# A change to a kernel

A Trainium2 kernel in raw Bass. Each change is traced through the code before it is run; then its result is given, and at the end why.

## The inputs

From the reference program:

~~~python
kernel_name = 'mk_xattn_ffn_d1_seqx_r2_db2d44'
~~~

The reference program's inputs, by name, type and shape:

~~~text
x: float32 [32, 512, 512]
ctx_1024: float32 [32, 512, 512]
L0_xattn_Wq: float32 [512, 512]
L0_xattn_bq: float32 [512]
L0_xattn_Wk: float32 [512, 512]
L0_xattn_bk: float32 [512]
L0_xattn_Wv: float32 [512, 512]
L0_xattn_bv: float32 [512]
L0_ffn_gate_weight: float32 [8, 512]
L0_ffn_ln_gamma: float32 [512]
L0_ffn_ln_beta: float32 [512]
L0_ffn_wi: float32 [8, 512, 2048]
L0_ffn_wo: float32 [8, 2048, 512]
L0_ffn_conf_w1: float32 [256, 512]
L0_ffn_conf_b1: float32 [256]
L0_ffn_conf_w2: float32 [1, 256]
L0_ffn_conf_b2: float32 [1]
L0_ffn_comp_w: float32 [1, 512]
L0_ffn_comp_b: float32 [1]
~~~

## The kernel

This version passes the check below. Parts that the changes do not touch are left out, as marked.

~~~python
import concourse.bass as bass
import numpy as np
from concourse import mybir
from contextlib import ExitStack
P = 128
BATCH, SEQ, DIM = 32, 512, 512
ROWT = SEQ // P
CB = DIM // P
EXPERTS, INNER = 8, 2048
CAPACITY = 2 * (4 * 1024) // EXPERTS
SLOTS = EXPERTS * CAPACITY
META = 8
ROW = DIM + META
# ... lines 14 to 18 left out
ISTEPS = INNER // P
# ... lines 20 to 56 left out
class Chain:
    def __init__(self, engine, sem, per):
        self.engine, self.sem, self.per = engine, sem, per
    def begin(self, round_, done=0):
        self.base, self.n = round_ * self.per, done
    def step(self, ins):
        self.n += 1
        ins.then_inc(self.sem, 1)
        return self.n
    def wait(self, n=None):
        self.engine.wait_ge(self.sem, self.base + (self.n if n is None else n))
    def end(self):
        assert self.n == self.per, (self.n, self.per)
def wait(engine, sem, value):
    if not isinstance(value, int) or value > 0:
        engine.wait_ge(sem, value)
def xattn_moe_kernel(nc, x, ctx_in, wq, wk, wv, bq, bk, bv, gate, gamma, beta, wi, wo, out):
    f32, f32r, bf16 = mybir.dt.float32, mybir.dt.float32r, mybir.dt.bfloat16
    i32, u32 = mybir.dt.int32, mybir.dt.uint32
# ... lines 76 to 86 left out
    slots = nc.dram_tensor("slots", [SLOTS, ROW], f32, kind="Internal").ap()
    outer = ExitStack()
    with outer:
        def sem(name):
            return outer.enter_context(nc.semaphore(name))
        eye = outer.enter_context(nc.sbuf_tensor("eye", [P, P], f32))
        gam, bet = (outer.enter_context(nc.sbuf_tensor(n, [P, CB], f32)) for n in ("gam", "bet"))
        w_raw = [outer.enter_context(nc.sbuf_tensor(f"w_raw{i}", [P, 2, 1024], f32)) for i in (0, 1)]
        raw_in = [sem(f"raw_in{i}") for i in (0, 1)]
        with ExitStack() as mem:
            def sb(name, shape, dt=f32):
                return mem.enter_context(nc.sbuf_tensor(name, shape, dt))
            def pb(name, shape):
                return mem.enter_context(nc.psum_tensor(name, shape, f32))
# ... lines 101 to 108 left out
            token = sb("token", [P, ROWT])
            iota8 = sb("iota8", [P, ROWT, EXPERTS])
            gate_t = sb("gate_t", [P, CB, EXPERTS])
# ... lines 112 to 117 stand in the diff
            bias16 = sb("bias16", [16, 3, 4, 8])
            running = sb("running", [P, EXPERTS])
# ... lines 120 to 126 left out
            def residual(b):
                return c_fold[:].rearrange("p a t n -> p (a t) n") if last_sequence(b) else x_res[:]
            re_buf = [sb(f"re{i}", [P, DIM]) for i in (0, 1)]
            s1, s2 = ([sb(f"{n}_{i}", [P, 2, 4, P]) for i in (0, 1)] for n in ("s1", "s2"))
            tri32, ones32 = s2[0][:, 0, 0], s2[0][:, 0, 1]
# ... lines 132 to 135 left out
            real_in = sb("real_in", [16, 3, 2, 4, 8])
            real_t = sb("real_t", [16, 2, 4, 4, 8])
# ... lines 138 to 146 stand in the diff
            st = [sb(f"st{i}", [P, ROWT]) for i in range(11)]
            q_scale, q_bias = sb("q_scale", [P, ROWT]), sb("q_bias", [P, ROWT])
            tt = [sb(f"tt{i}", [P, ROWT]) for i in range(6)]
            logit, over, e_over, cand, picked = (sb(n, [P, ROWT, EXPERTS]) for n in ("logit", "over", "e_over", "cand", "picked"))
            onehot = sb("onehot", [P, ROWT, EXPERTS], bf16)
            top = sb("top", [P, ROWT])
            first = sb("first", [P, ROWT])
            denom = sb("denom", [P, ROWT])
            rank = sb("rank", [P, ROWT])
            far = sb("far", [P, ROWT])
            slot_f = sb("slot_f", [P, ROWT])
            slot_i = sb("slot_i", [P, ROWT], i32)
            pair = [pb(f"pair{i}", [P, 2, 512]) for i in (0, 1)]
            xt_ps = [pb(f"xt_ps{i}", [P, 512]) for i in (0, 1)]
            even_ps, odd_ps = pb("even_ps", [P, 512]), pb("odd_ps", [P, 512])
            SETUP_DMAS = 15
# ... lines 163 to 166 left out
            setup_v = sem("setup_v")
# ... lines 168 to 170 left out
            slots_clear = sem("slots_clear")
            x_loaded, c_loaded, res_loaded = sem("x_loaded"), sem("c_loaded"), sem("res_loaded")
            last_res_loaded = sem("last_res_loaded")
            real_left, real_back = sem("real_left"), sem("real_back")
            real_loaded, real_stored = sem("real_loaded"), sem("real_stored")
            base_stored, scattered = sem("base_stored"), sem("scattered")
            sums1 = sem("sums1")
            stat1 = sem("stat1")
            q_ready = sem("q_ready")
            qf_ready, cf_ready = sem("qf_ready"), sem("cf_ready")
            f1_mm, f1_ev = sem("f1_mm"), sem("f1_ev")
            f2_mm, re_ready, conv = sem("f2_mm"), sem("re_ready"), sem("conv")
# ... lines 183 to 194 stand in the diff
            with nc.Block() as block:
                @block.sync
                def _(sp):
# ... lines 198 to 203 left out
                    def batch(b, back, ahead):
# ... lines 205 to 265 left out
                    with sp.Fori(1, BATCH - 2) as b:
                        batch(b, True, True)
                    batch(BATCH - 2, True, False)
                    batch(BATCH - 1, True, False)
                    sp.wait_ge(qf_ready, BATCH * 2)
                    sp.wait_ge(cf_ready, BATCH * 2)
                    for k in range(2):
                        load_weights(sp, w_raw, raw_in, wi, wo, 0, k)
                    store(BATCH - 1)
                    sp.wait_ge(base_stored, 16 * BATCH)
                    sp.wait_ge(scattered, 64 * BATCH)
                @block.tensor
                def _(pe):
                    pe.wait_ge(fwd_in, 16)
                    def dft(b, folded, ready, first_unit):
                        pe.wait_ge(ready, b * 2 + 2)
                        for u in range(4):
# ... lines 283 to 287 left out
                            for eo in range(2):
                                for t in range(2):
                                    last = nc.tensor.matmul(ps[:, eo * 256:eo * 256 + 256],
# ... lines 291 to 293 left out
                    def project(b, k, slots=(0, 1)):
# ... lines 295 to 303 left out
                        for s in slots:
                            for c in range(CB):
                                for n, (spec, w) in enumerate(terms):
                                    last = nc.tensor.matmul(pair[k % 2][:, s, :],
# ... lines 308 to 312 left out
                    def inverse(b, t):
                        if t == 0:
                            pe.wait_ge(ham, b * HAM + HAM_O)
                            pe.wait_ge(real_stored, b * 16 + 16)
                            wait(pe, route, b * ROUTE)
                        for tile, ps in ((0, even_ps), (1, odd_ps)):
                            if t:
                                pe.wait_ge(unfold, b * UNF + (2 if tile == 0 else 4))
                            for s in range(2):
                                last = nc.tensor.matmul(ps[:], inv[:, tile, s, t * P:(t + 1) * P],
# ... lines 323 to 337 stand in the diff
                        if t == 0:
                            pe.wait_ge(unfold, b * UNF + UNF)
                        for c in range(CB):
                            last = nc.tensor.matmul(even_ps[:, t * EXPERTS:(t + 1) * EXPERTS], x_tok_t[t % 2][:, c, :],
# ... lines 342 to 348 stand in the diff
                                last = nc.tensor.matmul(o, ones[:], onehot[:, u, :], start=(u == 0),
# ... lines 350 to 352 left out
                        last.then_inc(rank_mm, 1)
# ... lines 354 to 356 left out
                    project(0, 0)
# ... lines 358 to 408 stand in the diff
                        act.wait_ge(consts_in, 16 * SETUP_DMAS)
                        for n in range(2):
                            nc.scalar.activation(kv_raw[:, n], kv_raw[:, n], ACT.Copy, scale=memory_scale()).then_inc(scaled, 1)
# ... lines 412 to 414 left out
                    def row_sum(b, t, src, into, ready, read, sums, unused):
                        if t == 0:
                            act.wait_ge(*ready)
                            wait(act, *read)
                        if t > 1:
                            act.wait_ge(sums, b * SUMS + t - 1)
                        nc.scalar.activation(unused[t % 2][:], src[:, t, 0:DIM], ACT.Copy,
                                             accum_out=into[:, t:t + 1]).then_inc(sums, 1)
                    def square_sum(b, t, src, neg, into, mean, sums, unused):
                        if t == 0:
                            act.wait_ge(*mean)
                        act.wait_ge(sums, b * SUMS + 4 + t - 1)
                        nc.scalar.activation(unused[t % 2][:], src[:, t, 0:DIM], ACT.Square, bias=neg[:, t:t + 1],
                                             accum_out=into[:, t:t + 1]).then_inc(sums, 1)
                    def sum_x(b, t):
# ... lines 430 to 443 stand in the diff
                            nc.scalar.activation(q_rows[:, t, :], x_in[:, t, :], ACT.Identity, bias=q_bias[:, t:t + 1],
                                                 scale=q_scale[:, t:t + 1]).then_inc(q_ready, 1)
                    def spectra(b, spec, first_unit, free, between):
                        for u in range(4):
                            act.wait_ge(f1_mm, b * 8 + first_unit + u + 1)
# ... lines 449 to 456 stand in the diff
                        nc.scalar.activation(c_high[:], c_spec[:], ACT.Copy).then_inc(c_split, 1)
                    def real_parts(b, k):
                        tile, which = PROJ[k]
                        act.wait_ge(f2_mm, b * 6 + k + 1)
                        if k == 0:
                            wait(act, real_loaded, b * 16)
                        if tile == 0:
# ... lines 464 to 482 stand in the diff
                            if t < 2:
                                wait(act, logit_mm, b * 4)
                            else:
                                act.wait_ge(logit_mm, b * 4 + t - 1)
# ... lines 487 to 499 stand in the diff
                    q_of(0)
# ... lines 501 to 548 stand in the diff
                    s1c = Chain(pool, stat1, STAT1)
                    s2c = Chain(pool, stat2, STAT2)
                    rc = Chain(pool, real_step, REAL)
                    ts, tv = nc.gpsimd.tensor_scalar, nc.gpsimd.tensor_tensor
# ... lines 553 to 559 stand in the diff
                    def mean_of(c, b, sums, total, neg):
                        pool.wait_ge(sums, b * SUMS + 4)
                        c.begin(b)
                        c.step(tv(neg[:], total[:], k["minus_inv_dim"], ALU.mult))
                    def stats1(b):
                        c = s1c
                        pool.wait_ge(sums1, b * SUMS + SUMS)
# ... lines 567 to 578 left out
                        for _ in range(MAP_STEPS):
                            c.step(tv(u, s, k["r_map"], ALU.mult))
                            c.step(tv(v, k["one"], s, ALU.subtract)); c.wait()
                            c.step(tv(s, u, v, ALU.mult)); c.wait()
                        c.step(tv(s, s, k["strength"], ALU.mult)); c.wait()
                        c.step(tv(s, s, k["rest"], ALU.add)); c.wait()
                        c.step(tv(rs, s, pos[:], ALU.mult)); c.wait()
# ... lines 586 to 597 stand in the diff
                        c.step(tv(rstd, a, k["minus_half"], ALU.pow)); c.wait()
                        c.step(tv(r2, rstd, rstd, ALU.mult)); c.wait()
                        c.step(tv(v2, var, r2, ALU.mult)); c.wait()
                        c.step(tv(v2, v2, k["eps"], ALU.add)); c.wait()
                        c.step(tv(n2, v2, k["minus_half"], ALU.pow)); c.wait()
                        c.step(tv(a2, rstd, n2, ALU.mult))
                        c.step(tv(s1_, rstd, k["one"], ALU.add)); c.wait()
# ... lines 605 to 607 left out
                    def real_bins(b):
# ... lines 609 to 614 left out
                        for which, to in ((1, real_u), (2, real_p)):
# ... lines 616 to 632 left out
                            c.step(tv(real_v[:], real_t[:, :, 0], real_t[:, :, 1], ALU.add))
                            c.step(tv(real_t[:, :, 2], real_t[:, :, 2], real_t[:, :, 3], ALU.add)); c.wait()
                            c.step(tv(to[:], real_v[:], real_t[:, :, 2], ALU.add))
                            if which == 1:
# ... lines 637 to 662 stand in the diff
                        mean_of(s2c, b, sums2, sum2, neg2)
                    mean1(0)
                    stats1(0)
# ... lines 666 to 686 stand in the diff
                        wait(dve, f1_mm, users)
                        for eo, op in ((0, ALU.add), (1, ALU.subtract)):
                            v.tensor_tensor(dst[:, eo], src[:, 0:2], src[:, 2:4], op).then_inc(ready, 1)
# ... lines 690 to 693 left out
                    def context_low(b):
                        dve.wait_ge(c_split, b * 2 + 1)
                        v.tensor_tensor(c_low[:], c_spec[:], c_high[:].bitcast(f32), ALU.subtract).then_inc(c_split, 1)
# ... lines 697 to 709 left out
                    for n, (high, low) in enumerate(((w_kh, w_kl), (w_vh, w_vl))):
                        v.tensor_tensor(low[:], kv_raw[:, n], high[:].bitcast(f32), ALU.subtract).then_inc(w_split, 1)
                    dve.wait_ge(w_split, 2)
                    context_low(0)
# ... lines 714 to 719 stand in the diff
                        dve.wait_ge(re_ready, b * 6 + k + 1)
                        tile, which = PROJ[k]
                        dst = s1[tile] if which == 0 else s2[which - 1]
                        re = re_buf[k % 2][:].rearrange("p (h l e) -> p h l e", h=2, l=2)
                        im = pair[k % 2][:, 1, :].rearrange("p (h l e) -> p h l e", h=2, l=2)
                        a_b, d_c = dst[:, :, 0:2, :], down(dst, 3)
                        wy_re, xz_re, wy_im, xz_im = re[:, :, 0], re[:, :, 1], im[:, :, 0], im[:, :, 1]
                        v.tensor_tensor(a_b[:, 0], wy_re, xz_im, ALU.subtract).then_inc(conv, 1)
                        v.tensor_tensor(a_b[:, 1], xz_re, wy_im, ALU.add).then_inc(conv, 1)
                        v.tensor_tensor(d_c[0], wy_re, xz_im, ALU.add).then_inc(conv, 1)
                        v.tensor_tensor(d_c[1], wy_im, xz_re, ALU.subtract).then_inc(conv, 1)
# ... lines 731 to 739 left out
                    def hamilton(b, k, between=None):
                        products(b, k)
                        if between:
                            between()
                        sums(b, k)
# ... lines 745 to 762 left out
                    def back_to_parts(b, tile):
                        hc.wait()
                        r = r_spec[:, tile].rearrange("p s (h l) e -> p s h l e", h=2)
                        s = s1[tile]
                        d_c = down(s, 3)
                        both = bass.AP(d_c[0].tensor, d_c[0].offset, [list(d_c[0].ap[0]), [4 * P, 2], [-P, 2], [1, P]])
# ... lines 769 to 784 stand in the diff
                        dve.wait_ge(inv_mm, b * 4 + 2 * t + 2)
                        uc.wait(n)
                        uc.step(v.tensor_tensor(lo, lo, odd_ps[:], ALU.add))
# ... lines 788 to 810 stand in the diff
                        ro.step(v.tensor_tensor(running[:], running[:], odd_ps[:, ROWT * EXPERTS:(ROWT + 1) * EXPERTS], ALU.add))
                        ro.step(v.tensor_tensor(picked[:], cand[:], onehot[:], ALU.mult)); ro.wait()
                        ro.step(v.tensor_reduce(rank[:], picked[:], AX.X, ALU.add)); ro.wait()
                        ro.step(v.tensor_scalar(far[:], rank[:], float(CAPACITY), float(SKIPPED), ALU.is_ge, ALU.mult))
                        ro.step(v.scalar_tensor_tensor(slot_f[:], first[:], float(CAPACITY), rank[:], ALU.mult, ALU.add)); ro.wait()
                        ro.step(v.scalar_tensor_tensor(slot_i[:], slot_f[:], float(CAPACITY * EXPERTS), far[:], ALU.add, ALU.add))
                        ro.wait()
# ... lines 818 to 867 stand in the diff
    sp.dma_start(raw[:, 0].rearrange("p (c n) -> p c n", c=CB),
                 wi[bass.ds(e, 1), :, k * 256:(k + 1) * 256].rearrange("a (c p) n -> p (a c) n", p=P)
                 ).then_inc(raw_in[k % 2], 16)
    sp.dma_start(raw[:, 1].rearrange("p (c n) -> p c n", c=2),
                 wo[bass.ds(e, 1), k * 256:(k + 1) * 256, :].rearrange("a (c p) n -> p (a c) n", p=P)
                 ).then_inc(raw_in[k % 2], 16)
def experts(nc, outer, slots, eye, gam, bet, w_raw, raw_in, wi, wo, out):
    f32, f32r, u32 = mybir.dt.float32, mybir.dt.float32r, mybir.dt.uint32
    ALU, ACT = mybir.AluOpType, mybir.ActivationFunctionType
    def sem(name):
        return outer.enter_context(nc.semaphore(name))
    with ExitStack() as mem:
        def sb(name, shape, dt=f32):
            return mem.enter_context(nc.sbuf_tensor(name, shape, dt))
        def pb(name, shape):
            return mem.enter_context(nc.psum_tensor(name, shape, f32))
# ... lines 884 to 908 left out
        with nc.Block() as block:
# ... lines 910 to 957 left out
            def _(pe):
                def turn(e, g, c):
                    n = group(e, g)
                    pe.wait_ge(normed_ready, n * GT + GT)
                    wait(pe, tv_ready, n * CB + c - 1)
                    for t in range(GT):
                        last = nc.tensor.transpose(tr_ps[c % 2][:, t * P:(t + 1) * P], normed[:, t, c * P:(c + 1) * P], eye[:])
                    last.then_inc(tr_mm, 1)
# ... lines 966 to 1038 left out
                def residual(e, g):
                    n = group(e, g)
                    wait(act, mixed_ready, n * GT)
                    for t in range(GT):
                        nc.scalar.activation(res[:, t, :], got[g][:, t, 0:DIM], ACT.Identity,
                                             bias=got[g][:, t, DIM + 5:DIM + 6],
                                             scale=got[g][:, t, DIM + 4:DIM + 5]).then_inc(res_ready, 1)
# ... lines 1046 to 1146 left out
~~~

## The check

Each version is built for the chip and then run in the instruction-level simulator with its race detector on. The run must end, and the outputs must be finite and agree with the reference within bounds. A version can fail by a data race, a semaphore race, a deadlock, NaN or inf, wrong values, a read of memory that it has not written, or a refusal by the build. The simulator fills memory that was never written with NaN and refuses most reads of bytes that still belong to an earlier tile.

## Change 1, to the kernel above

~~~diff
--- before.py
+++ after.py
@@ -112,6 +112,7 @@
             gate_b = sb("gate_b", [P, CB, EXPERTS])
             gate_g = sb("gate_g", [P, CB, EXPERTS])
             gate_c = sb("gate_c", [P, EXPERTS])
+            gate_m = sb("gate_m", [P, EXPERTS])
             values = dict(minus_half=-0.5, half=0.5, minus_one=-1.0, zero=0.0, one=1.0, eps=EPS, dim=float(DIM), seq=float(SEQ),
                           inv_dim=1.0 / DIM, minus_inv_dim=-1.0 / DIM, inv_e=float(np.exp(-1.0)), r_map=R_MAP, strength=0.1, rest=1.0 - 0.1 * 0.5)
             const = {n: sb(n, [P, ROWT]) for n in values}
@@ -138,9 +139,8 @@
             real_u = sb("real_u", [16, 2, 4, 8])
             real_v = sb("real_v", [16, 2, 4, 8])
             real_p = sb("real_p", [16, 2, 4, 8])
-            rows = sb("rows", [P, ROWT, ROW])
-            x_tok = sb("x_tok", [P, ROWT, DIM])
-            empty = x_tok[:].rearrange("p t n -> p (t n)")[:, 0:ROW].rearrange("p (o n) -> p o n", o=1)
+            rows = [sb(f"rows{i}", [P, ROWT, ROW]) for i in (0, 1)]
+            empty = rows[1][:, 0:1, :]
             x_tok_t = [sb(f"x_tok_t{i}", [P, CB, P]) for i in (0, 1)]
             sum1, sum2, square1, square2, neg1, neg2 = (sb(n, [P, ROWT]) for n in ("sum1", "sum2", "square1", "square2", "neg1", "neg2"))
             unused = [[sb(f"unused{i}{j}", [P, DIM], bf16) for j in (0, 1)] for i in (0, 1)]
@@ -183,12 +183,14 @@
             ham = sem("ham")
             inv_mm, unfold = sem("inv_mm"), sem("unfold")
             sums2, stat2 = sem("sums2"), sem("stat2")
-            tok_ready, base_ready = sem("tok_ready"), sem("base_ready")
+            base_ready = sem("base_ready")
             g_mm, g_ev, logit_mm = sem("g_mm"), sem("g_ev"), sem("logit_mm")
             route, exp_done, rank_mm = sem("route"), sem("exp_done"), sem("rank_mm")
             real_step = sem("real_step")
-            SUMS, STAT1, STAT2, CONV, HAM, UNF, ROUTE, REAL = 8, 46, 12, 24, 54, 8, 16, 27
+            SUMS, STAT1, STAT2, CONV, HAM, UNF, ROUTE, REAL = 8, 46, 12, 24, 54, 8, 17, 27
             HAM_E, HAM_O = 27, 54
+            SETUP = 14
+            TILE_DONE = (3, 7, 4, 8)
             PROJ = [(0, 0), (0, 1), (0, 2), (1, 0), (1, 1), (1, 2)]
             def seq(v, b):
                 return v[bass.ds(b, 1), :, :].rearrange("a (t p) n -> p (a t) n", p=P)
@@ -323,15 +325,15 @@
                                                         r_spec[:, tile, s].rearrange("p c e -> p (c e)"),
                                                         start=(s == 0), stop=(s == 1))
                             last.then_inc(inv_mm, 1)
-                    def turn(b, t, f1_done):
-                        pe.wait_ge(tok_ready, b * 4 + t + 1)
+                    def turn(b, p, t, f1_done):
+                        pe.wait_ge(unfold, b * UNF + TILE_DONE[t])
                         if t < 2:
                             pe.wait_ge(f1_ev, f1_done)
                         else:
                             pe.wait_ge(g_ev, b * 4 + t - 1)
                         for c in range(CB):
                             last = nc.tensor.transpose(xt_ps[t % 2][:, c * P:(c + 1) * P],
-                                                       x_tok[:, t, c * P:(c + 1) * P], eye[:])
+                                                       rows[p][:, t, c * P:(c + 1) * P], eye[:])
                         last.then_inc(g_mm, 1)
                     def logits(b, t):
                         pe.wait_ge(g_ev, b * 4 + t + 1)
@@ -342,7 +344,7 @@
                                                     gate_g[:, c, :], start=(c == 0), stop=(c == CB - 1))
                         last.then_inc(logit_mm, 1)
                     def ranks(b):
-                        pe.wait_ge(route, b * ROUTE + 6)
+                        pe.wait_ge(route, b * ROUTE + 7)
                         for t in range(ROWT + 1):
                             o = odd_ps[:, t * EXPERTS:(t + 1) * EXPERTS]
                             for u in range(t):
@@ -358,51 +360,59 @@
                     pe.wait_ge(setup_v, 11)
                     for c in range(CB):
                         last = nc.tensor.matmul(even_ps[:, 0:EXPERTS], ones32, gate_b[:, c, :], start=(c == 0), stop=(c == CB - 1))
+                    for c in range(CB):
+                        last = nc.tensor.matmul(odd_ps[:, 0:EXPERTS], ones32, gate_g[:, c, :], start=(c == 0), stop=(c == CB - 1))
                     last.then_inc(setup_mm, 1)
                     pe.wait_ge(w_split, 2)
                     project(0, 1)
-                    pe.wait_ge(setup_v, 12)
+                    pe.wait_ge(setup_v, SETUP)
                     project(0, 2)
-                    def batch(b, back, ahead):
+                    def batch(b, p, back, ahead):
                         project(b, 3)
                         if back:
                             inverse(b - 1, 0)
                         project(b, 4)
                         if back:
                             inverse(b - 1, 1)
+                        project(b, 5)
                         if ahead:
                             dft(b + 1, c_fold, cf_ready, 0)
                             dft(b + 1, q_fold, qf_ready, 4)
-                        project(b, 5)
-                        router(b - 1, b * 8 + (16 if ahead else 8), back, ahead)
-                    def router(b, f1_done, back, ahead):
+                        router(b - 1, 1 - p, b * 8 + (16 if ahead else 8), back, ahead)
+                    def router(b, p, f1_done, back, ahead):
                         if ahead:
                             project(b + 2, 0, (0,))
                         if back:
-                            turn(b, 0, f1_done)
-                            turn(b, 1, f1_done)
+                            turn(b, p, 0, f1_done)
+                            turn(b, p, 1, f1_done)
                         if ahead:
                             project(b + 2, 0, (1,))
                         if back:
                             for t in range(2):
                                 logits(b, t)
-                                turn(b, t + 2, f1_done)
-                        if ahead:
-                            project(b + 2, 1)
+                                turn(b, p, t + 2, f1_done)
+                        if ahead:
+                            project(b + 2, 1, (0,))
                         if back:
                             logits(b, 2)
                             logits(b, 3)
                         if ahead:
+                            project(b + 2, 1, (1,))
                             project(b + 2, 2)
                         if back:
                             ranks(b)
-                    batch(0, False, True)
-                    with pe.Fori(1, BATCH - 1) as b:
-                        batch(b, True, True)
-                    batch(BATCH - 1, True, False)
+                    batch(0, 0, False, True)
+                    batch(1, 1, True, True)
+                    batch(2, 0, True, True)
+                    with pe.Fori(3, BATCH - 3, 2) as b:
+                        batch(b, 1, True, True)
+                        batch(b + 1, 0, True, True)
+                    batch(BATCH - 3, 1, True, True)
+                    batch(BATCH - 2, 0, True, True)
+                    batch(BATCH - 1, 1, True, False)
                     inverse(BATCH - 1, 0)
                     inverse(BATCH - 1, 1)
-                    router(BATCH - 1, BATCH * 8, True, False)
+                    router(BATCH - 1, 1, BATCH * 8, True, False)
                 @block.scalar
                 def _(act):
                     def scale_weights():
@@ -430,14 +440,10 @@
                         row_sum(b, t, x_in, sum1, (x_loaded, b * 16 + 16), (stat1, b * STAT1), sums1, unused[0])
                     def square_x(b, t):
                         square_sum(b, t, x_in, neg1, square1, (stat1, b * STAT1 + 1), sums1, unused[0])
-                    def sum_x2(b, t):
-                        row_sum(b, t, rows, sum2, (unfold, b * UNF + UNF), (stat2, b * STAT2), sums2, unused[1])
-                    def square_x2(b, t):
-                        square_sum(b, t, rows, neg2, square2, (stat2, b * STAT2 + 1), sums2, unused[1])
-                    def all_tiles(b, *steps):
-                        for step in steps:
-                            for t in range(ROWT):
-                                step(b, t)
+                    def sum_x2(b, p, t):
+                        row_sum(b, t, rows[p], sum2, (unfold, b * UNF + UNF), (stat2, b * STAT2), sums2, unused[1])
+                    def square_x2(b, p, t):
+                        square_sum(b, t, rows[p], neg2, square2, (stat2, b * STAT2 + 1), sums2, unused[1])
                     def q_of(b):
                         act.wait_ge(stat1, b * STAT1 + STAT1)
                         for t in range(ROWT):
@@ -449,8 +455,8 @@
                             if u == 0:
                                 wait(act, *free)
                             nc.scalar.activation(spec[:, u, :], xt_ps[u % 2][:], ACT.Copy).then_inc(f1_ev, 1)
-                            for step, b_ in between:
-                                step(b_, u)
+                            for step, *of in between:
+                                step(*of, u)
                     def context_high(b):
                         act.wait_ge(f1_ev, b * 8 + 4)
                         wait(act, f2_mm, b * 6)
@@ -464,19 +470,12 @@
                             nc.scalar.activation(real_row[0:1, which], pair[k % 2][0:1, :, :], ACT.Copy)
                         wait(act, conv, b * CONV + (k - 1) * 4)
                         nc.scalar.activation(re_buf[k % 2][:], pair[k % 2][:, 0, :], ACT.Copy).then_inc(re_ready, 1)
-                    def tokens(b):
+                    def base_of(b, p):
                         act.wait_ge(stat2, b * STAT2 + STAT2)
-                        wait(act, logit_mm, b * 4)
-                        act.wait_ge(slots_clear, 64)
                         for t in range(ROWT):
-                            nc.scalar.activation(x_tok[:, t, :], rows[:, t, 0:DIM], ACT.Identity,
-                                                 bias=rows[:, t, DIM + 3:DIM + 4],
-                                                 scale=rows[:, t, DIM + 2:DIM + 3]).then_inc(tok_ready, 1)
-                    def base_of(b):
-                        for t in range(ROWT):
-                            nc.scalar.activation(residual(b)[:, t, :], rows[:, t, 0:DIM], ACT.Identity,
-                                                 bias=rows[:, t, DIM + 5:DIM + 6],
-                                                 scale=rows[:, t, DIM + 4:DIM + 5]).then_inc(base_ready, 1)
+                            nc.scalar.activation(residual(b)[:, t, :], rows[p][:, t, 0:DIM], ACT.Identity,
+                                                 bias=rows[p][:, t, DIM + 5:DIM + 6],
+                                                 scale=rows[p][:, t, DIM + 4:DIM + 5]).then_inc(base_ready, 1)
                     def token_blocks(b, tiles):
                         for t in tiles:
                             act.wait_ge(g_mm, b * 4 + t + 1)
@@ -487,13 +486,26 @@
                             nc.scalar.activation(x_tok_t[t % 2][:].rearrange("p c e -> p (c e)"), xt_ps[t % 2][:],
                                                  ACT.Copy).then_inc(g_ev, 1)
                     def exps(b):
-                        act.wait_ge(route, b * ROUTE + 3)
+                        act.wait_ge(route, b * ROUTE + 4)
                         nc.scalar.activation(e_over[:], over[:], ACT.Exp).then_inc(exp_done, 1)
                     def spectra_c(b, *between):
                         spectra(b, c_spec, 0, (c_split, b * 2), between)
                     def spectra_q(b, *between):
                         spectra(b, q_spec, 4, (f2_mm, b * 6 - 2), between)
-                    all_tiles(0, sum_x, square_x)
+                    def sums_x(b):
+                        for t in range(ROWT):
+                            sum_x(b, t)
+                    def squares_x(b):
+                        for t in range(ROWT):
+                            square_x(b, t)
+                    def sums_x2(b, p):
+                        for t in range(ROWT):
+                            sum_x2(b, p, t)
+                    def squares_x2(b, p):
+                        for t in range(ROWT):
+                            square_x2(b, p, t)
+                    sums_x(0)
+                    squares_x(0)
                     spectra_c(0)
                     scale_weights()
                     weight_high(0, w_kh)
@@ -501,48 +513,51 @@
                     weight_high(1, w_vh)
                     context_high(0)
                     spectra_q(0)
-                    all_tiles(1, sum_x, square_x)
+                    sums_x(1)
+                    squares_x(1)
                     real_parts(0, 0)
                     real_parts(0, 1)
-                    def batch(b, back, ahead, ahead2):
-                        if ahead:
-                            q_of(b + 1)
+                    def batch(b, p, back, ahead, ahead2):
                         real_parts(b, 2)
                         real_parts(b, 3)
+                        if ahead:
+                            q_of(b + 1)
                         real_parts(b, 4)
-                        of_x2 = [[(step, b - 1)] if back else [] for step in (sum_x2, square_x2)]
-                        of_x = [[(step, b + 2)] if ahead2 else [] for step in (sum_x, square_x)]
-                        if ahead:
-                            spectra_c(b + 1, *of_x[0])
-                        if back:
-                            all_tiles(b - 1, sum_x2)
-                        if ahead:
-                            spectra_q(b + 1, *of_x2[1], *of_x[1])
+                        if back:
+                            sums_x2(b - 1, 1 - p)
+                        real_parts(b, 5)
+                        if ahead:
+                            spectra_c(b + 1, *([(square_x2, b - 1, 1 - p)] if back else []))
+                            context_high(b + 1)
+                            spectra_q(b + 1, *([(sum_x, b + 2)] if ahead2 else []))
                         else:
-                            all_tiles(b - 1, square_x2)
-                        real_parts(b, 5)
-                        if back:
-                            tokens(b - 1)
+                            squares_x2(b - 1, 1 - p)
+                        if ahead2:
+                            squares_x(b + 2)
+                        if back:
                             token_blocks(b - 1, (0, 1))
                         if ahead:
-                            context_high(b + 1)
                             real_parts(b + 1, 0)
                         if back:
                             token_blocks(b - 1, (2, 3))
-                            base_of(b - 1)
+                            base_of(b - 1, 1 - p)
                         if ahead:
                             real_parts(b + 1, 1)
                         if back:
                             exps(b - 1)
-                    batch(0, False, True, True)
-                    with act.Fori(1, BATCH - 2) as b:
-                        batch(b, True, True, True)
-                    batch(BATCH - 2, True, True, False)
-                    batch(BATCH - 1, True, False, False)
-                    all_tiles(BATCH - 1, sum_x2, square_x2)
-                    tokens(BATCH - 1)
+                    batch(0, 0, False, True, True)
+                    batch(1, 1, True, True, True)
+                    batch(2, 0, True, True, True)
+                    with act.Fori(3, BATCH - 3, 2) as b:
+                        batch(b, 1, True, True, True)
+                        batch(b + 1, 0, True, True, True)
+                    batch(BATCH - 3, 1, True, True, True)
+                    batch(BATCH - 2, 0, True, True, False)
+                    batch(BATCH - 1, 1, True, False, False)
+                    sums_x2(BATCH - 1, 1)
+                    squares_x2(BATCH - 1, 1)
                     token_blocks(BATCH - 1, range(ROWT))
-                    base_of(BATCH - 1)
+                    base_of(BATCH - 1, 1)
                     exps(BATCH - 1)
                 @block.gpsimd
                 def _(pool):
@@ -553,7 +568,7 @@
                     k = {n: t[:] for n, t in const.items()}
                     for n, v in values.items():
                         nc.gpsimd.memset(k[n], v).then_inc(zeroed, 1)
-                    for dst, v in ((ones32, 1.0), (running[:], 0.0), (rows[:], 0.0), (empty, 0.0)):
+                    for dst, v in ((ones32, 1.0), (running[:], 0.0), (rows[0][:], 0.0), (rows[1][:], 0.0)):
                         nc.gpsimd.memset(dst, v).then_inc(zeroed, 1)
                     pool.wait_ge(zeroed, ZEROED - 1)
                     pool.wait_ge(pos_in, 16)
@@ -586,12 +601,12 @@
                         c.step(tv(q_scale[:], rs, rstd, ALU.mult)); c.wait()
                         c.step(tv(q_bias[:], neg1[:], q_scale[:], ALU.mult))
                         c.end()
-                    def stats2(b):
+                    def stats2(b, p):
                         c = s2c
                         pool.wait_ge(sums2, b * SUMS + SUMS)
                         a, rstd, r2, v2, n2, var = (z[:] for z in tt)
                         neg = neg2[:]
-                        meta = rows[:, :, DIM:DIM + META]
+                        meta = rows[p][:, :, DIM:DIM + META]
                         a2, nb2, s1_, nb = (meta[:, :, k] for k in (2, 3, 4, 5))
                         c.step(tv(var, square2[:], k["inv_dim"], ALU.mult)); c.wait()
                         c.step(tv(a, var, k["eps"], ALU.add)); c.wait()
@@ -637,26 +652,25 @@
                                 c.wait()
                             left = real_u[:]
                         c.end()
-                    def scatter(b):
+                    def scatter(b, p):
                         pool.wait_ge(route, b * ROUTE + ROUTE)
                         pool.wait_ge(base_ready, b * 4 + 4)
                         tv(token[:], token[:], k["seq"], ALU.add).then_inc(token_next, 1)
                         for t in range(ROWT):
                             nc.gpsimd.indirect_dma_start(
                                 slots, bass.IndirectOffsetOnAxis(ap=slot_i[:, t:t + 1].bitcast(u32), axis=0),
-                                rows[:, t, :], None, bounds_check=SLOTS - 1, oob_is_err=False).then_inc(scattered, 16)
-                    def batch(b, product, router, ahead):
+                                rows[p][:, t, :], None, bounds_check=SLOTS - 1, oob_is_err=False).then_inc(scattered, 16)
+                    def batch(b, p, product, router, ahead):
                         if product:
                             real_bins(b - 1)
-                        if ahead:
-                            mean1(b + 1)
                         if router:
                             mean2(b - 2)
-                            stats2(b - 2)
-                        if ahead:
+                            stats2(b - 2, p)
+                        if ahead:
+                            mean1(b + 1)
                             stats1(b + 1)
                         if router:
-                            scatter(b - 2)
+                            scatter(b - 2, p)
                     def mean1(b):
                         mean_of(s1c, b, sums1, sum1, neg1)
                     def mean2(b):
@@ -666,21 +680,23 @@
                     pool.wait_ge(consts_in, 16 * SETUP_DMAS)
                     ts(bias16[:], bias16[:], float(SEQ), 0.0, ALU.mult, ALU.add).then_inc(zeroed, 1)
                     pool.wait_ge(zeroed, ZEROED)
-                    batch(0, False, False, True)
-                    batch(1, True, False, True)
+                    batch(0, 0, False, False, True)
+                    batch(1, 1, True, False, True)
                     pool.wait_ge(slots_clear, 64)
-                    with pool.Fori(2, BATCH - 1) as b:
-                        batch(b, True, True, True)
-                    batch(BATCH - 1, True, True, False)
+                    with pool.Fori(2, BATCH - 2, 2) as b:
+                        batch(b, 0, True, True, True)
+                        batch(b + 1, 1, True, True, True)
+                    batch(BATCH - 2, 0, True, True, True)
+                    batch(BATCH - 1, 1, True, True, False)
                     real_bins(BATCH - 1)
-                    for b in (BATCH - 2, BATCH - 1):
+                    for b, p in ((BATCH - 2, 0), (BATCH - 1, 1)):
                         mean2(b)
-                        stats2(b)
-                        scatter(b)
+                        stats2(b, p)
+                        scatter(b, p)
                 @block.vector
                 def _(dve):
                     v = nc.vector
-                    setup = Chain(dve, setup_v, 12)
+                    setup = Chain(dve, setup_v, SETUP)
                     hc, uc, ro = Chain(dve, ham, HAM), Chain(dve, unfold, UNF), Chain(dve, route, ROUTE)
                     def fold(b, src, dst, ready, source, users):
                         dve.wait_ge(*source)
@@ -714,6 +730,9 @@
                     folds_c(1)
                     dve.wait_ge(setup_mm, 1)
                     setup.step(v.tensor_copy(gate_c[:], even_ps[:, 0:EXPERTS]))
+                    setup.step(v.tensor_scalar(gate_m[:], odd_ps[:, 0:EXPERTS], 1.0 / DIM, None, ALU.mult))
+                    setup.wait()
+                    setup.step(v.tensor_tensor(gate_g[:], gate_g[:], bass.AP(gate_m[:].tensor, gate_m[:].offset, [list(gate_m[:].ap[0]), [0, CB], [1, EXPERTS]]), ALU.subtract))
                     setup.end()
                     setup.wait()
                     def convert(b, k):
@@ -769,16 +788,18 @@
                         hc.step(v.tensor_tensor(r[:, :, :, 0], s[:, :, 0:2, :], both, ALU.add))
                         hc.step(v.tensor_tensor(r[:, 0, :, 1], s[:, 1, 0:2, :], d_c[1], ALU.subtract))
                         hc.step(v.tensor_tensor(r[:, 1, :, 1], d_c[0], s[:, 0, 0:2, :], ALU.subtract))
-                    def add_attended(b, t):
+                    def add_attended(b, p, t):
                         if t == 0:
                             uc.begin(b)
                             if last_sequence(b):
                                 dve.wait_ge(last_res_loaded, 16)
                             else:
                                 dve.wait_ge(res_loaded, b * 16 + 16)
-                            wait(dve, scattered, b * 64)
-                            wait(dve, base_ready, b * 4)
-                        lo, hi = rows[:, t, 0:DIM], rows[:, t + 2, 0:DIM]
+                            wait(dve, scattered, (b - 1) * 64)
+                            wait(dve, base_ready, (b - 1) * 4)
+                            if p:
+                                dve.wait_ge(slots_clear, 64)
+                        lo, hi = rows[p][:, t, 0:DIM], rows[p][:, t + 2, 0:DIM]
                         dve.wait_ge(inv_mm, b * 4 + 2 * t + 1)
                         uc.step(v.tensor_tensor(lo, residual(b)[:, t, :], even_ps[:], ALU.add))
                         n = uc.step(v.tensor_tensor(hi, residual(b)[:, t + 2, :], even_ps[:], ALU.add))
@@ -788,23 +809,26 @@
                         uc.step(v.tensor_tensor(hi, hi, odd_ps[:], ALU.subtract))
                         if t == 1:
                             uc.end()
-                    def choose(b):
+                    def choose(b, p):
                         dve.wait_ge(logit_mm, b * 4 + 4)
+                        dve.wait_ge(stat2, b * STAT2 + STAT2)
                         wait(dve, rank_mm, b)
                         ro.begin(b)
                         lg = even_ps[:, 0:ROWT * EXPERTS].rearrange("p (t e) -> p t e", t=ROWT)
-                        ro.step(v.tensor_tensor(logit[:], lg, bass.AP(gate_c[:].tensor, gate_c[:].offset, [list(gate_c[:].ap[0]), [0, ROWT], [1, EXPERTS]]), ALU.add)); ro.wait()
+                        a2 = rows[p][:, :, DIM + 2:DIM + 3]
+                        ro.step(v.tensor_tensor(logit[:], lg, a2.broadcast_to([P, ROWT, EXPERTS]), ALU.mult)); ro.wait()
+                        ro.step(v.tensor_tensor(logit[:], logit[:], bass.AP(gate_c[:].tensor, gate_c[:].offset, [list(gate_c[:].ap[0]), [0, ROWT], [1, EXPERTS]]), ALU.add)); ro.wait()
                         ro.step(v.tensor_reduce(top[:], logit[:], AX.X, ALU.max)); ro.wait()
                         ro.step(v.tensor_tensor(over[:], logit[:], top[:].unsqueeze(2).broadcast_to([P, ROWT, EXPERTS]), ALU.subtract)); ro.wait()
                         ro.step(v.scalar_tensor_tensor(cand[:], over[:], 0.0, iota8[:], ALU.is_ge, ALU.mult)); ro.wait()
                         ro.step(v.tensor_reduce(first[:], cand[:], AX.X, ALU.min)); ro.wait()
                         ro.step(v.tensor_tensor(onehot[:], iota8[:], first[:].unsqueeze(2).broadcast_to([P, ROWT, EXPERTS]), ALU.is_equal))
-                    def place(b):
+                    def place(b, p):
                         dve.wait_ge(exp_done, b + 1)
                         ro.step(v.tensor_reduce(denom[:], e_over[:], AX.X, ALU.add)); ro.wait()
-                        ro.step(v.reciprocal(rows[:, :, DIM + 1], denom[:]))
+                        ro.step(v.reciprocal(rows[p][:, :, DIM + 1], denom[:]))
                         wait(dve, token_next, b)
-                        ro.step(v.tensor_scalar(rows[:, :, DIM].bitcast(i32), token[:], 1.0, None, ALU.mult))
+                        ro.step(v.tensor_scalar(rows[p][:, :, DIM].bitcast(i32), token[:], 1.0, None, ALU.mult))
                         dve.wait_ge(rank_mm, b + 1)
                         rk = odd_ps[:, 0:ROWT * EXPERTS].rearrange("p (t e) -> p t e", t=ROWT)
                         ro.step(v.tensor_tensor(cand[:], rk, bass.AP(running[:].tensor, running[:].offset, [list(running[:].ap[0]), [0, ROWT], [1, EXPERTS]]), ALU.add)); ro.wait()
@@ -818,50 +842,55 @@
                         ro.end()
                     convert(0, 0)
                     convert(0, 1)
-                    def batch(b, back, ahead, ahead2):
+                    def batch(b, p, back, ahead, ahead2):
                         hc.begin(b, 12)
                         convert(b, 2)
+                        hamilton(b, 2)
+                        if back:
+                            add_attended(b - 1, 1 - p, 0)
+                        convert(b, 3)
                         if ahead:
                             folds_q(b + 1)
-                        if back:
-                            add_attended(b - 1, 0)
-                        hamilton(b, 2)
-                        convert(b, 3)
-                        if back:
-                            add_attended(b - 1, 1)
+                        convert(b, 4)
+                        if back:
+                            add_attended(b - 1, 1 - p, 1)
                         wait(dve, inv_mm, b * 4)
                         back_to_parts(b, 0)
-                        convert(b, 4)
                         hamilton(b, 4)
+                        convert(b, 5)
+                        hamilton(b, 5)
+                        back_to_parts(b, 1)
+                        hc.end()
+                        if ahead:
+                            context_low(b + 1)
                         if ahead2:
                             folds_c(b + 2)
-                        convert(b, 5)
-                        hamilton(b, 5, (lambda: context_low(b + 1)) if ahead else None)
                         if ahead:
                             convert(b + 1, 0)
-                        back_to_parts(b, 1)
-                        hc.end()
+                        if back:
+                            choose(b - 1, 1 - p)
                         if ahead:
                             convert(b + 1, 1)
-                        if back:
-                            choose(b - 1)
-                        if ahead:
-                            first_product(b + 1, (lambda: place(b - 1)) if back else None)
+                            first_product(b + 1, (lambda: place(b - 1, 1 - p)) if back else None)
                         else:
-                            place(b - 1)
+                            place(b - 1, 1 - p)
                     def first_product(b, between):
                         hc.begin(b)
                         hamilton(b, 1, between)
                     first_product(0, None)
-                    batch(0, False, True, True)
-                    with dve.Fori(1, BATCH - 2) as b:
-                        batch(b, True, True, True)
-                    batch(BATCH - 2, True, True, False)
-                    batch(BATCH - 1, True, False, False)
-                    add_attended(BATCH - 1, 0)
-                    add_attended(BATCH - 1, 1)
-                    choose(BATCH - 1)
-                    place(BATCH - 1)
+                    batch(0, 0, False, True, True)
+                    batch(1, 1, True, True, True)
+                    batch(2, 0, True, True, True)
+                    with dve.Fori(3, BATCH - 3, 2) as b:
+                        batch(b, 1, True, True, True)
+                        batch(b + 1, 0, True, True, True)
+                    batch(BATCH - 3, 1, True, True, True)
+                    batch(BATCH - 2, 0, True, True, False)
+                    batch(BATCH - 1, 1, True, False, False)
+                    add_attended(BATCH - 1, 1, 0)
+                    add_attended(BATCH - 1, 1, 1)
+                    choose(BATCH - 1, 1)
+                    place(BATCH - 1, 1)
         experts(nc, outer, slots, eye, gam, bet, w_raw, raw_in, wi, wo, out)
 def load_weights(sp, w_raw, raw_in, wi, wo, e, k):
     raw = w_raw[k % 2]
~~~

### Trace

1. The diff, in order.
   - `gate_m` [P, 8] is added.
   - `rows` becomes two buffers, `x_tok` goes, and `empty` becomes `rows[1][:, 0:1, :]`.
   - `tok_ready` goes. ROUTE goes from 16 to 17. SETUP=14 and TILE_DONE are new.
   - PE: `turn` transposes `rows[p]`. `ranks` waits at +7. A `gate_g` column sum goes into `odd_ps`. `project(b, 5)` moves before the dfts. Loops are unrolled by two.
   - ACT: `tokens` is removed, sums are reordered, and `exps` waits at +4.
   - Pool: memset of both rows; `stats2` and `scatter` take p; `mean1` moves later.
   - DVE: two more setup steps. `add_attended` waits `scattered` (b-1)*64 and `base_ready` (b-1)*4. `choose` multiplies by a2. The batch is reordered.

2. Space. `x_tok` was 8192 bytes per partition. The second `rows` is 4*520*4 = 8320, and `gate_m` is 32. Growth is 160 bytes, so this closes.

3. Do the setup counts meet? The old total was 12 with `gate_c` as the last step, so 11 precede it. `gate_c`, `gate_m` and the `gate_g` subtraction give 14. PE waits `setup_v` 14 before `project(0, 2)`, hence before any logits read of the new `gate_g`. `gate_m` is `tensor_scalar` from PSUM to SBUF on DVE, with one PSUM input, which is legal. `last.then_inc(setup_mm, 1)` sits on the second group's last matmul; the skill states that matmuls complete in program order, so it covers `even_ps` too.

4. Is the arithmetic the same? Centring each gate column gives x·(g - mean g) = (x - mean x)·g. The multiply by a2, which is `rstd*n2`, then restores the normalised logit, and `gate_c` is added after. Values agree up to rounding.

5. Route counts. `choose`: mult 1, add 2, max 3, over 4, cand 5, first 6, onehot 7. `place`: 8 denom, 9 reciprocal, 10 token, 11 cand, 12 running, 13 picked, 14 rank, 15 far, 16 slot_f, 17 slot_i. `exps` at +4 and `ranks` at +7 fit, and `ro.end()` sees 17.

6. TILE_DONE. `add_attended(t=0)` yields steps 1 and 2, then tile 0 at 3 and tile 2 at 4. With t=1, tile 1 finishes at 7 and tile 3 at 8. The tuple (3, 7, 4, 8), indexed by tile, agrees.

7. Parities and trips. PE, ACT and DVE run 0, 1, 2, then `Fori(3, 29, 2)` for 3 to 28, then 29, 30, 31. Batch b handles b-1 with `1 - p`: batch 3 (p=1) uses `rows[0]` for sequence 2. Pool runs 0, 1, then 2 to 29, then 30, 31; `stats2(b - 2, p)` has b-2 of the same parity. The last pair is (30, 0), (31, 1). All consistent.

8. Can the reordering deadlock? `choose(b-1)` waits stat2 of b-1, made in Pool batch b+1 after `real_bins(b)`. That needs `real_parts` of b, which ACT issues in batch b before `spectra_c`, and converts of b, which precede `choose` on DVE. `squares_x(b+2)` waits `mean1(b+2)`, which Pool now runs after `stats2(b-1)`; that needs squares_x2(b-1), issued earlier in `spectra_c`. PE `project(b, 5)` precedes the dft, so `context_high(b+1)` waiting `f2_mm` (b+1)*6 is fed. No cycle shows; the SP body is left out.

9. Is `rows[1]` first written safely? Pool memsets it, the slot-clearing DMAs read it, and `add_attended` writes it first for b=1 after `dve.wait_ge(slots_clear, 64)`. Sequence 1 is the first with p=1, so this closes. The columns `stats2` does not write stay zero from the memset.

10. What does `wait(dve, scattered, (b - 1) * 64)` prove? For b=5 it asks 256, the sum for scatters 0 to 4 being 320. It is meant to mean scatters 0 to 3 landed, of which 3 last read `rows[1]`. Can scatter 4's increments be among the 256? `scatter(4)` waits `route` at 85, which `place(4)` supplies in DVE batch 5, and `base_ready` 20, from ACT batch 5. `add_attended(5)` stands in DVE batch 6, after `place(4)`. Pool batch 6 needs `real_bins(5)`, `stats2(4)` and `stats1(7)`, none of which depends on `add_attended(5)`. So `scatter(4)` may be issued before that wait passes.

11. Does anything finish `scatter(3)` before `scatter(4)` starts? Pool waits `route` and `base_ready`, not `scattered`. `place(4)` follows `add_attended(4)`, which asked only 192, that is, scatters 0 to 2. So eight DMAs, four of each scatter, may be in flight on one semaphore. The skill's DMA page says that such a wait can pass early through a later DMA's engine completions, and that same-queue DMAs are not ordered. A value of 256 can then be made of part of scatter 3 and part of scatter 4, while `rows[1]` is still being read. The old wait, b*64, named every scatter issued so far and could be met one way only. This one does not close.

12. `slot_i` has one copy. Previously the b*64 wait put every earlier scatter's end before `place(b)`. Now `place(5)` writes `slot_i` with only scatters 0 to 3 asked for. `choose(5)` waits stat2 for 5, whose Pool steps follow the issue of `scatter(4)`, not its completion. If the indices are read at issue on Pool this is ordered; if by the asynchronous DMA, it is a data race. The Trainium skill does not say when the index operand is released.

13. Other reuse of `rows[p]`. `base_ready` (b-1)*4 covers `base_of(b-2)`, on in-order ACT. PE's transposes of b-2 are before `logit_mm`, which `choose(b-2)` awaited. `token` is protected by `token_next`. These close.

14. Weighing. Arithmetic, counts and legality hold. The weak point is the lagged wait on the shared `scattered` semaphore from b=2 on, present on every trip, with the single `slot_i` behind it. The likeliest failure is a semaphore race; a data race on `slot_i` or `rows` comes second. A pass remains possible if the checker takes Pool-queue DMAs as completing in order.

Verdict before the run: it fails with a semaphore race (chance of passing: 38 in 100).

### Result

The version failed with a data race.

~~~text
RaceCondition: Single-core race (core 0)
WRITE(slot_i) without proper synchronization with prior op READ(slot_i) that updates scattered to 16, but this WRITE only waited on scattered >= 0.
Prior Instruction I-3872 :  PL DMACopy out=[dt.float32@slots_set:[[520, 8192], [1, 520]]] in=[dt.float32@rows0_set:[[2080, 128], [1, 520]], dt.uint32@slot_i_set:[[4, 128], [1, 1]], R[Pool_val_8191_3870]] queue=qPoolDynamic mode=Copy oob_is_err=False cce_op=AluOpType.bypass single_packet=False ant_dge_precooked=False  update:S[scattered]+=16
Current Instruction I-5020 : DVE TensorScalarPtr wait:S[route]>=33 out=[dt.int32@slot_i_set:[[4, 128], [1, 4]]] in=[dt.float32@slot_f_set:[[4, 128], [1, 4]], 8192, dt.float32@far_set:[[4, 128], [1, 4]]] op0=AluOpType.add reverse0=False op1=AluOpType.add reverse1=False apply_transpose=False is_tensor_scalar_addr=False is_scalar_tensor_tensor=True is_tensor_tensor_scan=False negate_second_output=False  update:S[route]++1
~~~

## Trying a fix

Step 12 found this fault. I-3872 is `scatter(0)` reading `slot_i`; I-5020, at `route` 17 + 16 = 33, is `place(1)` writing it, with `add_attended(1)` having asked `scattered` for 0. `place(b)` must wait for b*64 before that write.

~~~diff
--- before.py
+++ after.py
@@ -838,4 +838,5 @@
                         ro.step(v.tensor_scalar(far[:], rank[:], float(CAPACITY), float(SKIPPED), ALU.is_ge, ALU.mult))
                         ro.step(v.scalar_tensor_tensor(slot_f[:], first[:], float(CAPACITY), rank[:], ALU.mult, ALU.add)); ro.wait()
+                        wait(dve, scattered, b * 64)
                         ro.step(v.scalar_tensor_tensor(slot_i[:], slot_f[:], float(CAPACITY * EXPERTS), far[:], ALU.add, ALU.add))
                         ro.wait()
~~~

All earlier scatters now finish before `slot_i` changes, and `scatter(b)` follows through `route`. The lagged wait of `add_attended(b)` is safe too: `scatter(b-1)` comes after the increments which that wait counts. No deadlock is added, since `choose(b)` already needs `stat2` of b, made after `scatter(b-1)` is issued. No count or space changes. The remaining risk is a fault elsewhere in the reordered batches, including the left-out SP body. Chance of passing: 77 in 100.

The patched version passed the check.

The run confirms that a full wait before the `slot_i` write satisfies the checker; the patched version was not run on a chip. The patch cures the fault. It gives up the overlap of `scatter(b-1)` with the last route step of `place(b)`, the write of `slot_i`, and with the DVE work behind it up to `add_attended(b+1)`, while `add_attended(b)` keeps its lag. "`place(b)` must wait for b*64" is too strong: an index copy and a semaphore for each parity would serve too.

## Why change 1 failed

The deciding rule comes from the message: in this kernel, the index read of an indirect DMA stays open until its completion semaphore is waited for. Before the change, `add_attended(b)` asked for every earlier scatter, and `place(b)` follows it on DVE, so that wait protected `slot_i`. Whether a chip is harmed is unclear: the Trainium skill's DMA page has Pool cores build the descriptors, so the index bytes may be read well before completion.

The trace in hindsight. Step 12 reached the right buffer and the right lost protection, yet left it as a question hung on when the index operand is released, and step 14 ranked it second. It ran the arithmetic only for `place(5)`. The first affected trip, sequence 1, was not run: `(b - 1) * 64` gives 0 there and `if not isinstance(value, int) or value > 0` drops the wait. `.then_inc(scattered, 16)` is the only completion signal for the index read, so `place(1)` wrote `slot_i` with nothing that ordered the write after the read of `scatter(0)`.

Steps 10 and 11 count correctly: 256 can be met by parts of two scatters. The increments of `scatter(4)` were ordered neither after that wait nor after the increments it counts, which is a race; the failing run stopped at `slot_i` and did not report it. The patched version lacks it: `place(4)` asks for 256 before it writes `slot_i`, and `scatter(4)` follows `place(4)`, so scatters 0 to 3 are complete by then.

Step 9 errs in its last sentence, though nothing turned on it: `add_attended` writes columns 0 to DIM - 1 and `place` writes columns DIM and DIM + 1, so in the printed code only DIM + 6 and DIM + 7 stay zero from the memset. Step 8 puts all of the `real_parts` of b in ACT batch b; parts 0 and 1 are issued one batch earlier, or before batch 0 for sequence 0, which leaves its conclusion as it was.

To carry over. When a wait is relaxed by one round because one buffer was doubled, list every other operand that the old wait protected, the index tile of an indirect DMA included, and evaluate the new threshold on the first trip, where it may be zero.
